# A change to a kernel

A Trainium2 kernel in raw Bass. Each change is traced through the code before it is run; then its result is given, and at the end why.

## The inputs

The reference program's inputs, by name, type and shape:

~~~text
x: float32 [1024, 128]
src: int32 [32768]
dst: int32 [32768]
edge_attr_64: float32 [32768, 64]
L0_gnn_mW1: float32 [320, 256]
L0_gnn_mb1: float32 [256]
L0_gnn_mW2: float32 [256, 256]
L0_gnn_mb2: float32 [256]
L0_gnn_mW3: float32 [256, 128]
L0_gnn_mb3: float32 [128]
L0_gnn_uW1: float32 [384, 256]
L0_gnn_ub1: float32 [256]
L0_gnn_uW2: float32 [256, 256]
L0_gnn_ub2: float32 [256]
L0_gnn_uW3: float32 [256, 128]
L0_gnn_ub3: float32 [128]
L1_gnn_W: float32 [128, 128]
L1_gnn_b: float32 [128]
~~~

## The kernel

This version passes the check below. Parts that the changes do not touch are left out, as marked.

~~~python
from contextlib import ExitStack
import concourse.bass as bass
from concourse import mybir
P = 128
ALU = mybir.AluOpType
ACT = mybir.ActivationFunctionType
F32 = mybir.dt.float32
F32R = mybir.dt.float32r
BF16 = mybir.dt.bfloat16
F16 = mybir.dt.float16
I32 = mybir.dt.int32
AX_X = mybir.AxisListType.X
LN_EPS = 1e-5
def gnn_preln_kernel(nc, x, src_cols, dst_cols, edge_attr_t, mW1, mb1, mW2, mb2_cols, mW3, mb3,
                     uW1, ub1_cols, uW2, ub2_cols, uW3, ub3, gcn_W, gcn_b, out):
    N, D = x.shape
    TILES = src_cols.shape[1]
    ED = edge_attr_t.shape[0]
    H = mW2.shape[0]
    NC = N // P
    KH = H // P
    GT = 4
    GE = GT * P
    GROUPS = TILES // GT
    HB = 512
    GB = 3
    NH = N // HB
    HC = NC // NH
    halves_by_m = [(n, m) for n in range(NH) for m in range(KH)]
    VT = 6
    NW = 64
    WD = N // NW
    WK = WD * NC
    PAIRS = NW // 2
    PD = 2 * WD
    PK = 2 * WK
    MORE = NW * TILES
    WARM = 12
    PAD = 2 * VT
    CAP = 4096
    PIECES = NC * NC
    HOT = 4
    PAIR_ATT = 32
    DR, DN, DP = 3, 342, 344
    IN_ROWS = (0, 2)
    DT = GT - 1
    assert D == P and 2 * ED == P and H == 2 * P and GROUPS % 2 == 0
    table_a = nc.dram_tensor("table_a", [N, H], F32).ap()
    table_b = nc.dram_tensor("table_b", [N, H], F32).ap()
    with ExitStack() as ctx:
        def sb(name, shape, dt=F32):
            return ctx.enter_context(nc.sbuf_tensor(name, shape, dt))
        def sem(name):
            return ctx.enter_context(nc.semaphore(name))
        bank = [ctx.enter_context(nc.psum_tensor(f"bank{i}", [P, HB], F32)) for i in range(8)]
# ... lines 56 to 65 left out
        x_sb = sb("x_sb", [P, NC, D])
# ... lines 67 to 79 left out
        ub3_all = sb("ub3_all", [P, D])
# ... lines 81 to 83 left out
        ident = sb("ident", [P, P])
# ... lines 85 to 91 left out
        root = sb("root", [P, 2, NC])
# ... lines 93 to 124 left out
        oh_low = sb("oh_low", [P, HOT, VT, P], BF16)
        oh_key = sb("oh_key", [P, HOT, VT, WK], BF16)
        ct_sb = sb("ct_sb", [P, NC, N])
        into_part = sb("into_part", [P, N])
        from_part = sb("from_part", [P, PAIRS, NC])
        deg_out = sb("deg_out", [P, NC])
        deg_in = sb("deg_in", [P, NC])
        cnt = sb("cnt", [P, NC])
        cb3 = sb("cb3", [P, NC, D])
        passes_f = sb("passes_f", [1, 2])
        passes_i = sb("passes_i", [1, 2], I32)
        zero_r = sb("zero_r", [1, P], F32R)
        mark = sb("mark", [1, 1])
# ... lines 138 to 152 left out
        ct_all = ct_sb[:, :, :].rearrange("p c n -> p (c n)")
# ... lines 154 to 156 left out
        xb_sb = x_sb
# ... lines 158 to 164 left out
        got = rows_sb[:, :].rearrange("p (b t s n) -> p b t s n", b=GB, t=GT, s=2)
# ... lines 166 to 175 left out
        ld_w = sem("ld_w")
        consts_pool = sem("consts_pool")
# ... lines 178 to 187 left out
        xb_ready = sem("xb_ready")
# ... lines 189 to 206 left out
        w_psum = sem("w_psum")
        w_out = sem("w_out")
# ... lines 209 to 212 left out
        ct_zero = sem("ct_zero")
        into_ready = sem("into_ready")
# ... lines 215 to 217 left out
        ga_done = [[sem(f"ga_done{b}_{j}") for j in range(GT)] for b in range(GB)]
        gb_done = [[sem(f"gb_done{b}_{j}") for j in range(GT)] for b in range(GB)]
        pair_added = sem("pair_added")
# ... lines 221 to 245 left out
        x1_ready = sem("x1_ready")
        var2_ready = sem("var2_ready")
        std2_ready = sem("std2_ready")
        h2n_ready = sem("h2n_ready")
        passes_ready = sem("passes_ready")
        zero_ready = sem("zero_ready")
        self_added = sem("self_added")
        ct_pass = sem("ct_pass")
        agg_pass = sem("agg_pass")
        h_part_hi = sem("h_part_hi")
        h_part_lo = sem("h_part_lo")
        agg_ready = sem("agg_ready")
        xw_psum = sem("xw_psum")
# ... lines 259 to 263 left out
        def exists(g):
            return not isinstance(g, int) or 0 <= g < GROUPS
        def wait(engine, semaphore, value):
            if not isinstance(value, int) or value > 0:
                engine.wait_ge(semaphore, value)
        FILL = 2
        def made_in(g):
            if g < FILL:
                return [2 * (g + 1), 2 * (g + 1) + 1]
            return [w for w in (g + 2 + FILL,) if w < NW]
        def counted_in(g):
            if 0 <= g <= FILL:
                return [2 * g, 2 * g + 1]
            return [w for w in (g + 1 + FILL,) if FILL < g and w < NW]
        def summed_in(g):
            pairs = [p for p in range(PAIRS) if 2 * p + 1 in counted_in(g - 1)]
            return pairs[0] if pairs else None
        LAST_SUM = NW - 1 - FILL
        FIRST = -2
        def is_first(g):
            return isinstance(g, int) and g == 0
        def run_groups(engine, group, start, after=None):
            for g in range(start, GROUPS + 1):
                group(g, g % 2, g // 2)
                if after and g in after:
                    after[g]()
        @block.sync
        def _(sp):
            for n in range(NH):
                sp.dma_start(x_sb[:, n * HC:(n + 1) * HC, :],
                             x[n * HB:(n + 1) * HB, :].rearrange("(c p) d -> p c d", p=P)).then_inc(ld_x[n], 16)
            sp.dma_start(w1_sb[:, :, :], mW1[0:2 * D, :].rearrange("(k p) n -> p k n", p=P)).then_inc(ld_w1, 16)
            sp.dma_start(u1_sb[:, :, :], uW1.rearrange("(k p) n -> p k n", p=P)).then_inc(ld_u, 16)
            sp.dma_start(w2_sb[:, :, :], mW2.rearrange("(k p) n -> p k n", p=P)).then_inc(ld_u, 16)
            sp.dma_start(dst_i, dst_cols).then_inc(ld_idx, 16)
            sp.dma_start(src_i, src_cols).then_inc(ld_idx, 16)
            sp.dma_start(b1_all[:, :], mb1.partition_broadcast(P)).then_inc(ld_b1, 16)
            loads = [
                (w1e_sb[0:ED, :], mW1[2 * D:2 * D + ED, :]),
                (w1e_sb[ED:P, :], mW1[2 * D:2 * D + ED, :]),
                (ub1_sb[:, :], ub1_cols),
                (b2_sb[:, :], mb2_cols),
                (w3_sb[:, :, :], mW3.rearrange("(k p) n -> p k n", p=P)),
                (b3_all[:, :], mb3.partition_broadcast(P)),
                (u2_sb[:, :, :], uW2.rearrange("(k p) n -> p k n", p=P)),
                (ub2_sb[:, :], ub2_cols),
                (u3_sb[:, :, :], uW3.rearrange("(k p) n -> p k n", p=P)),
                (ub3_all[:, :], ub3.partition_broadcast(P)),
                (gw_sb[:, :], gcn_W),
                (gb_all[:, :], gcn_b.partition_broadcast(P)),
            ]
            for to, frm in loads:
                sp.dma_start(to, frm).then_inc(ld_w, 16)
            def load_edges(g, b):
                cols = edge_attr_t[:, bass.ds(g * GE, GE)]
                sp.dma_start(e_raw[0:ED, b, :], cols).then_inc(e_loaded[b], 16)
                sp.dma_start(e_raw[ED:P, b, :], cols).then_inc(e_loaded[b], 16)
            load_edges(0, 0)
            load_edges(1, 1)
            for pair in range(NC // 2):
                sp.wait_ge(tab_a_ready, pair + 1)
                rows = slice(2 * pair * P, 2 * (pair + 1) * P)
                sp.dma_start(table_a[rows, :].rearrange("(c p) n -> p c n", p=P),
                             tab_sb[:, 2 * pair:2 * pair + 2, 0, :]).then_inc(tab_a_stored, 16)
            for pair in range(NC // 2):
                sp.wait_ge(tab_b_ready, pair + 1)
                rows = slice(2 * pair * P, 2 * (pair + 1) * P)
                sp.dma_start(table_b[rows, :].rearrange("(c p) n -> p c n", p=P),
                             tab_sb[:, 2 * pair:2 * pair + 2, 1, :]).then_inc(tab_b_stored, 16)
            for i in range(GROUPS // 2 - 1):
                for b in range(2):
                    sp.wait_ge(e_lo_ready, 2 * i + b + 1)
                    load_edges(2 * i + b + 2, b)
            for pair in range(NC // 2):
                sp.wait_ge(out_ready, pair + 1)
                rows = slice(2 * pair * P, 2 * (pair + 1) * P)
                sp.dma_start(out[rows, :].rearrange("(c p) d -> p c d", p=P),
                             o_sb[:, 2 * pair:2 * pair + 2, :]).then_inc(stored, 16)
            sp.wait_ge(stored, 16 * NC // 2)
        @block.gpsimd
        def _(pool):
            steps = [0]
            def step(ins):
                steps[0] += 1
                ins.then_inc(pool_step, 1)
                pool.wait_ge(pool_step, steps[0])
# ... lines 350 to 375 left out
            nc.gpsimd.tensor_tensor(w2_lo[:, :, :], w2_sb[:, :, :], w2_hi[:, :, :].bitcast(F32),
                                    ALU.subtract).then_inc(w_lo_ready, 1)
            pool.wait_ge(ld_idx, 32)
            pool.wait_ge(tab_a_stored, 16 * NC // 2)
            def gather_a(g, t):
                b, tile = g % GB, g * GT + t
                nc.gpsimd.indirect_dma_start(
                    got[:, b, t, 0, :], None, table_a,
                    bass.IndirectOffsetOnAxis(ap=ends_i[:, 0, tile:tile + 1], axis=0),
                ).then_inc(ga_done[b][t], 16)
            def gather_b(g, t):
                b, tile = g % GB, g * GT + t
                nc.gpsimd.indirect_dma_start(
                    got[:, b, t, 1, :], None, table_b,
                    bass.IndirectOffsetOnAxis(ap=ends_i[:, 1, tile:tile + 1], axis=0),
                ).then_inc(gb_done[b][t], 16)
            for t in range(GT):
                gather_a(0, t)
            pool.wait_ge(tab_b_stored, 16 * NC // 2)
            for t in range(GT):
                gather_b(0, t)
            for g in range(1, GROUPS):
                if g == 2:
                    pool.wait_ge(uh_psum, KH * NH)
                if g >= GB:
                    pool.wait_ge(z1t_psum, KH * (g - GB + 1))
                for t in range(GT):
                    gather_a(g, t)
                    gather_b(g, t)
            pool.wait_ge(ld_w, 16 * 12)
            nc.gpsimd.tensor_tensor(xb_sb[:, :, :], x_sb[:, :, :],
                                    ub3_all[:, :].unsqueeze(1).broadcast_to([P, NC, D]), ALU.add).then_inc(xb_ready, 1)
            pool.wait_ge(into_ready, 1)
            diagonal = ct_all[:, 0:(NC - 1) * (N + P)].rearrange("p (s n) -> p s n", n=N + P)[:, :, 0:P]
            nc.gpsimd.tensor_tensor(diagonal, diagonal, ident[:, :].unsqueeze(1).broadcast_to([P, NC - 1, P]), ALU.add)
            diagonal = ct_all[:, (NC - 1) * (N + P):NC * N]
            nc.gpsimd.tensor_tensor(diagonal, diagonal, ident[:, :], ALU.add).then_inc(self_added, 1)
        @block.tensor
        def _(pe):
            pe.wait_ge(consts_pool, 7)
            def turn_ends():
                pe.wait_ge(ends_ready, 1)
                for half in range(2):
                    mm = nc.tensor.transpose(bank[6][:, half * P:(half + 1) * P], dst_f[:, half * P:(half + 1) * P], ident[:, :])
                mm.then_inc(ends_turned, 1)
            def spread_ends():
                pe.wait_ge(end_mm_ready, 1)
                for which in range(2):
                    for half in range(2):
                        col = end_mm[:, half, which:which + 1].broadcast_to([P, NW])
                        mm = nc.tensor.matmul(bank[7][0:NW, (2 * which + half) * P:(2 * which + half + 1) * P], col,
                                              ident[:, :], start=(which == 0 and half == 0), stop=True,
                                              skip_group_check=True)
                mm.then_inc(end_mm_psum, 1)
            def turn_starts():
                pe.wait_ge(lo_ready, 1)
                nc.tensor.matmul(bank[6][0:1, 0:NW], lo_c[:, :], ident[0:NW, 0:NW], start=True, stop=True,
                                 skip_group_check=True)
                nc.tensor.matmul(bank[6][0:1, NW:2 * NW], more_c[:, :], upto[:, :], start=False, stop=True,
                                 skip_group_check=True).then_inc(lo_psum, 1)
            def keep_busy(times):
                for _ in range(times):
                    nc.tensor.matmul(bank[5][:, 0:P], ident[:, :], ident[:, :], start=True, stop=True)
# ... lines 439 to 489 left out
            def first_layer(g, b, n, k):
# ... lines 491 to 498 left out
                for t in range(GT):
                    if k == 0 and t % 2 == 0:
                        pe.wait_ge(pair_added, 2 * g + (t // 2 + 1))
                    mm = nc.tensor.matmul(z1t_bank[k][:, t * P:(t + 1) * P], got[:, g % GB, t, 0, part], ident[:, :],
                                          start=False, stop=True, is_transpose=True, skip_group_check=True)
                mm.then_inc(z1t_psum, 1)
            def second_layer(g, b, m):
                if m == 0:
                    pe.wait_ge(h1_lo_ready, 2 * g + 2)
                wait(pe, h2_ready, 2 * g + m - 1)
                parts = [(w, a, k) for w, a in ((w2_hi, h1_hi), (w2_lo, h1_hi), (w2_hi, h1_lo)) for k in range(KH)]
                for n, (w, a, k) in enumerate(parts):
                    mm = nc.tensor.matmul(z2_bank[m][:, :], w[:, k, m * P:(m + 1) * P], a[:, b, k, :],
                                          start=(n == 0), stop=(n == len(parts) - 1))
                mm.then_inc(z2_psum, 1)
            def messages(g):
                pe.wait_ge(h2_ready, 2 * g + 2)
                wait(pe, m_lo_ready, g)
                for t in range(GT):
                    for k in range(KH):
                        mm = nc.tensor.matmul(msg_bank[:, t * D:(t + 1) * D], h2_sb[:, k, t * P:(t + 1) * P],
                                              w3_sb[:, k, :], start=(t == 0 and k == 0), stop=(k == KH - 1),
                                              skip_group_check=True)
                mm.then_inc(m_psum, 1)
            def wait_incidence(g, t):
                if t < DT:
                    pe.wait_ge(inc_ready, DT * g + (t + 1))
                else:
                    pe.wait_ge(last_inc_ready, g + 1)
            def scatter(g, b, t):
                if t == 0:
                    pe.wait_ge(m_lo_ready, g + 1)
                wait_incidence(g, t)
                for part in (m_hi, m_lo):
                    for n in range(NH):
                        mm = nc.tensor.matmul(acc_bank[n][:, :], part[:, b, t, :], inc[:, t, n * HB:(n + 1) * HB],
                                              start=(is_first(g) and t == 0 and part is m_hi), stop=False,
                                              skip_group_check=True)
                mm.then_inc(scattered, 1)
            def count_window(w):
                pe.wait_ge(w_hot, w + 1)
                if w % 2 == 0:
                    wait(pe, w_out, w // 2 - 1)
                at = (w // 2) % 2 * PK + w % 2 * WK
                for j in range(VT):
                    mm = nc.tensor.matmul(bank[2][:, at:at + WK], oh_low[:, w % HOT, j, :], oh_key[:, w % HOT, j, :],
                                          start=(j == 0), stop=(j == VT - 1), skip_group_check=True)
                mm.then_inc(w_psum, 1)
            def more_windows():
                visits = pe.value_load(rows_i[0:1, 2 * NW - 1:2 * NW], min_val=1, max_val=MORE)
                with pe.Fori(0, visits) as v:
                    pe.wait_ge(more_hot, v + 1)
                    nc.tensor.matmul(bank[2][:, 0:WK], oh_low[:, 0, 0, :], oh_key[:, 0, 0, :],
                                     start=True, stop=True, skip_group_check=True).then_inc(more_psum, 1)
            def count_ends():
                pe.wait_ge(into_ready, 1)
                for c in range(NC):
                    mm = nc.tensor.matmul(bank[2][:, HB // 2 + HC * 4 + c:HB // 2 + HC * 4 + c + 1], into_part[:, c * P:(c + 1) * P], ones_col[:, :],
                                          start=(c == 0), stop=True, skip_group_check=True)
                mm.then_inc(into_psum, 1)
            def add_bias_of_sums():
                pe.wait_ge(cb3_ready, 1)
                for c in range(NC):
                    nc.tensor.matmul(acc_bank[c // 4][:, (c % 4) * P:(c % 4 + 1) * P], cb3[:, c, :], ident[:, :],
                                     start=False, stop=False, is_transpose=True, skip_group_check=True)
            def last_scatter(g, b):
                pe.wait_ge(m_lo_ready, g + 1)
                for n in range(NH):
                    for t in range(GT):
                        if n == 0:
                            wait_incidence(g, t)
                        for part in (m_hi, m_lo):
                            mm = nc.tensor.matmul(acc_bank[n][:, :], part[:, b, t, :], inc[:, t, n * HB:(n + 1) * HB],
                                                  start=False, stop=(t == GT - 1 and part is m_lo),
                                                  skip_group_check=True)
                    mm.then_inc(sums_ready, 1)
# ... lines 575 to 611 left out
            def update_second(n, m):
                if m == 0:
                    pe.wait_ge(u1_ready, KH * (n + 1))
                for kk in range(KH):
                    mm = nc.tensor.matmul(u2_bank[n][m][:, :], u2_sb[:, kk, m * P:(m + 1) * P],
                                          uh_sb[:, kk, n * HB:(n + 1) * HB], start=(kk == 0), stop=(kk == KH - 1))
                mm.then_inc(u2_psum, 1)
            def update_third(n):
                pe.wait_ge(u2_ready, KH * (n + 1))
                for c in range(n * HC, (n + 1) * HC):
                    for kk in range(KH):
                        mm = nc.tensor.matmul(u3_bank[n][:, (c % HC) * D:(c % HC + 1) * D],
                                              u_a[:, kk, c * P:(c + 1) * P], u3_sb[:, kk, :],
                                              start=(kk == 0 and c % HC == 0), stop=(kk == KH - 1), skip_group_check=True)
                mm.then_inc(u3_psum, 1)
# ... lines 627 to 632 left out
            def times_w(n):
                pe.wait_ge(agg_ready, n + 1)
                for c in range(n * HC, (n + 1) * HC):
                    mm = nc.tensor.matmul(xw_bank[c // 2][:, (c % 2) * D:(c % 2 + 1) * D], agg_sb[:, c * P:(c + 1) * P],
                                          gw_sb[:, :], start=(c % 2 == 0), stop=True, skip_group_check=True)
                    if c % 2:
                        mm.then_inc(xw_psum, 1)
# ... lines 640 to 661 left out
        def _(act):
# ... lines 663 to 670 left out
            nc.scalar.activation(u_node[:, 1, :], u1_sb[:, 2, :], ACT.Copy, scale=-1.0).then_inc(u_node_ready, 1)
            nc.scalar.copy(w2_hi[:, :, :], w2_sb[:, :, :]).then_inc(w_hi_ready, 1)
            for n in range(NH):
                act.wait_ge(ht_psum, n + 1)
                nc.scalar.activation(h_hi[:, n * HB:(n + 1) * HB], bank[n][:, :], ACT.Relu).then_inc(h_hi_ready, 1)
            for pair in range(NC // 2):
                act.wait_ge(tab_psum, pair + 1)
                nc.scalar.copy(tab_sb[:, 2 * pair:2 * pair + 2, 0, :],
                               tab_bank[pair][:, :].rearrange("p (c n) -> p c n", c=2)).then_inc(tab_a_ready, 1)
            def clear_counts(chunks):
                for c in chunks:
                    nc.scalar.activation(ct_sb[:, c, :], iota_h[:, 0:N], ACT.Copy, scale=0.0).then_inc(ct_zero, 1)
            act.wait_ge(dve_step, 2)
            clear_counts(range(0, NC - 2))
            def relu_first(g, b, k):
                act.wait_ge(z1t_psum, KH * g + k + 1)
                wait(act, z2_psum, 2 * g - 2)
                nc.scalar.activation(h1_hi[:, b, k, :], z1t_bank[k][:, :], ACT.Relu).then_inc(h1_hi_ready, 1)
            def relu_second(g, m):
                act.wait_ge(z2_psum, 2 * g + m + 1)
                wait(act, m_psum, g)
                nc.scalar.activation(h2_sb[:, m, :], z2_bank[m][:, :], ACT.Relu, bias=b2_sb[:, m:m + 1]).then_inc(h2_ready, 1)
            def distance(g, t):
                if t < DT:
                    wait(act, inc_ready, DT * (g - 1) + t + 1)
                else:
                    wait(act, last_inc_ready, g)
                to, of = dist[:, t, 0:N], iota_h[:, 0:N]
                if t in IN_ROWS:
                    to = dist[:, t, :].rearrange("p (r n) -> p r n", r=DR)[:, :, 0:DN]
                    of = iota_h[:, :].rearrange("p (r n) -> p r n", r=DR)
                nc.scalar.activation(to, of, ACT.Abs,
                                     bias=neg_mid[:, bass.ds(g * GT + t, 1)]).then_inc(dist_ready, 1)
            def last_gap(g):
                act.wait_ge(dist_ready, GT * g + GT)
                nc.scalar.activation(dist[:, DT, 0:N], dist[:, DT, 0:N], ACT.Abs,
                                     bias=neg_gap[:, bass.ds(g * GT + DT, 1)]).then_inc(gap_ready, 1)
            def last_incidence(g):
                act.wait_ge(gap_ready, g + 1)
                wait(act, scattered, GT * g)
                tile = bass.ds(g * GT + DT, 1)
                nc.scalar.activation(inc[:, DT, 0:N], dist[:, DT, 0:N], ACT.Relu, bias=times[:, tile],
                                     scale=neg_times[:, tile]).then_inc(last_inc_ready, 1)
            def high_messages(g, b):
                act.wait_ge(m_psum, g + 1)
                wait(act, scattered, GT * (g - 1))
                nc.scalar.copy(m_hi[:, b, :, :].rearrange("p t d -> p (t d)"), msg_bank[:, :]).then_inc(m_hi_ready, 1)
            def round_edges(g, b, n):
                act.wait_ge(e_loaded[b], 32 * (n + 1))
                wait(act, z1t_psum, KH * (g - 2) + 1)
                nc.scalar.copy(e_parts[:, b, :], e_raw[:, b, :]).then_inc(e_hi_ready, 1)
            def group(g, b, i):
                now, nxt, past = exists(g), exists(g + 1), exists(g - 1)
# ... lines 724 to 727 left out
                if now:
                    relu_second(g, 0)
                if past:
                    distance(g - 1, 3)
                if now:
                    relu_second(g, 1)
                if past:
                    last_gap(g - 1)
                if nxt:
                    relu_first(g + 1, 1 - b, 0)
                if past:
                    last_incidence(g - 1)
                if nxt:
                    relu_first(g + 1, 1 - b, 1)
                if now:
                    distance(g, 0)
                    high_messages(g, b)
                    distance(g, 1)
            act.wait_ge(ld_w, 16 * 12)
            for k in range(KH * NH):
                m, n = k // NH, k % NH
                act.wait_ge(uh_psum, k + 1)
                nc.scalar.activation(uh_sb[:, m, n * HB:(n + 1) * HB], bank[k % 2][:, :], ACT.Identity,
                                     bias=ub1_sb[:, m:m + 1]).then_inc(uh_ready, 1)
            clear_counts(range(NC - 2, NC))
            nc.scalar.copy(w1e_hi[:, :], w1e_sb[:, :]).then_inc(w1e_hi_ready, 1)
            round_edges(0, 0, 0)
            act.wait_ge(mids_ready, 1)
            run_groups(act, group, FIRST + 1)
            act.wait_ge(sums_ready, 1)
            nc.scalar.copy(sum_t[:, 0:HB], acc_bank[0][:, :]).then_inc(sum_ready[0], 1)
            for k, (n, m) in enumerate(halves_by_m):
                act.wait_ge(u1_added, k + 1)
# ... lines 761 to 766 left out
            for n in range(NH):
                half = slice(n * HC, (n + 1) * HC)
                act.wait_ge(var2_ready, n + 1)
                nc.scalar.activation(root[:, :, half], root[:, :, half], ACT.Sqrt).then_inc(std2_ready, 1)
                act.wait_ge(h2n_ready, n + 1)
                nc.scalar.activation(m_hi[:, n, :, :], h_sb[:, half, :], ACT.Relu).then_inc(h_part_hi, 1)
            nc.scalar.activation(gelu_1[:, :], ones_col[0:1, :], ACT.Gelu)
            act.wait_ge(passes_ready, 1)
            passes = act.value_load(passes_i[0:1, 0:1], min_val=1, max_val=2)
            act.wait_ge(agg_pass, passes + 1)
            for n in range(NH):
                nc.scalar.copy(agg_sb[:, n * HB:(n + 1) * HB], agg_bank[n][:, :]).then_inc(agg_ready, 1)
            for pair in range(NC // 2):
                part = slice(2 * pair, 2 * pair + 2)
# ... lines 781 to 783 left out
        def _(dve):
            steps = [0]
            def step(ins):
                steps[0] += 1
                ins.then_inc(dve_step, 1)
            def settle():
                dve.wait_ge(dve_step, steps[0])
            def row_stats(rows, chunks, ready):
                for c in chunks:
                    step(nc.vector.bn_stats(stats[:, c, :], rows[:, c, :]))
                settle()
                for c in chunks:
                    step(nc.vector.bn_aggr(mv[:, c, :], stats[:, c, :]))
                settle()
                part = slice(chunks[0], chunks[-1] + 1)
                nc.vector.tensor_scalar(root[:, 0, part], mv[:, part, 1], LN_EPS, None, ALU.add).then_inc(ready, 1)
            def normalise(rows, chunks, final):
                part = slice(chunks[0], chunks[-1] + 1)
                step(nc.vector.reciprocal(inv_root[:, 0, part], root[:, 0, part]))
                settle()
                for c in chunks:
                    hh = nc.vector.tensor_scalar(h_sb[:, c, :], rows[:, c, :], mv[:, c, 0:1], rstd[:, c:c + 1],
                                                 ALU.subtract, ALU.mult)
                hh.then_inc(final, 1)
# ... lines 808 to 842 left out
            for pair in range(NC // 2):
                dve.wait_ge(tab_psum, NC // 2 + pair + 1)
                nc.vector.tensor_tensor(tab_sb[:, 2 * pair:2 * pair + 2, 1, :],
                                        tab_bank[pair][:, :].rearrange("p (c n) -> p c n", c=2),
                                        b1_all[:, :].unsqueeze(1).broadcast_to([P, 2, H]), ALU.add).then_inc(tab_b_ready, 1)
            def low_edges(g, b):
                dve.wait_ge(e_hi_ready, g + 1)
                nc.vector.tensor_tensor(e_parts[ED:P, b, :], e_raw[ED:P, b, :], e_parts[ED:P, b, :].bitcast(F32),
                                        ALU.subtract).then_inc(e_lo_ready, 1)
            def low_first(g, b, k):
                dve.wait_ge(h1_hi_ready, KH * g + k + 1)
                nc.vector.scalar_tensor_tensor(h1_lo[:, b, k, :], z1t_bank[k][:, :], 0.0,
                                               h1_hi[:, b, k, :].bitcast(F32), ALU.max,
                                               ALU.subtract).then_inc(h1_lo_ready, 1)
            def low_messages(g, b):
                dve.wait_ge(m_hi_ready, g + 1)
                nc.vector.tensor_tensor(m_lo[:, b, :, :].rearrange("p t d -> p (t d)"), msg_bank[:, :],
                                        m_hi[:, b, :, :].rearrange("p t d -> p (t d)").bitcast(F32),
                                        ALU.subtract).then_inc(m_lo_ready, 1)
            def incidence(g, t):
                dve.wait_ge(dist_ready, GT * g + (t + 1))
                wait(dve, scattered, GT * g + (t - 3))
                tile = bass.ds(g * GT + t, 1)
                to, of = inc[:, t, 0:N], dist[:, t, 0:N]
                if t in IN_ROWS:
                    to = inc[:, t, :].rearrange("p (r n) -> p r n", r=DR)
                    of = dist[:, t, :].rearrange("p (r n) -> p r n", r=DR)[:, :, 0:DN]
                nc.vector.tensor_scalar(to, of, half_gap[:, tile], times[:, tile],
                                        ALU.is_equal, ALU.mult).then_inc(inc_ready, 1)
            def group(g, b, i):
                now, nxt, past = exists(g), exists(g + 1), exists(g - 1)
                makes = made_in(g)
                steady = makes and g >= FILL
                if steady:
                    w = makes[0]
                    tile0 = window_tile(w)
                    one_hots(w, tile0, (0, 1))
                if past:
                    incidence(g - 1, 1)
                if nxt:
                    add_pairs(g + 1)
                if steady:
                    one_hots(w, tile0, (2,))
                if past:
                    incidence(g - 1, 2)
                if exists(g + 2):
                    low_edges(g + 2, b)
                if nxt:
                    low_first(g + 1, 1 - b, 0)
                if steady:
                    one_hots(w, tile0, (3,))
                if nxt:
                    low_first(g + 1, 1 - b, 1)
                if steady:
                    one_hots(w, tile0, (4, 5))
                if now:
                    incidence(g, 0)
                    low_messages(g, b)
                if not steady:
                    for w in makes:
                        one_hots(w, window_tile(w), range(VT))
                pair = summed_in(g)
                if pair is not None:
                    pair_out(pair)
            def add_pairs(g):
                b, n = g % GB, g // GB
                for half in range(2):
                    tiles = slice(2 * half, 2 * half + 2)
                    for t in (2 * half, 2 * half + 1):
                        dve.wait_ge(ga_done[b][t], 16 * (n + 1))
                        dve.wait_ge(gb_done[b][t], 16 * (n + 1))
                    nc.vector.tensor_tensor(got[:, b, tiles, 0, :], got[:, b, tiles, 0, :], got[:, b, tiles, 1, :],
                                            ALU.add).then_inc(pair_added, 1)
            def window_tile(w):
                return dve.value_load(rows_i[0:1, bass.ds(w, 1)], min_val=0, max_val=TILES - 1)
            def one_hot(slot, j, tile, base):
                nc.vector.tensor_scalar(oh_low[:, slot, j, :], iota_h[:, 0:P], low_f[:, bass.ds(tile, 1)], None, ALU.is_equal)
                return nc.vector.tensor_scalar(oh_key[:, slot, j, :], iota_h[:, 0:WK], key_f[:, bass.ds(tile, 1)], base,
                                               ALU.subtract, ALU.is_equal)
            def one_hots(w, tile0, tiles):
                if tiles[0] == 0:
                    wait(dve, w_psum, w - HOT + 1)
                base = minus_base[:, bass.ds(w, 1)]
                for j in tiles:
                    hot = one_hot(w % HOT, j, tile0 + j, base)
                    if j == VT - 1:
                        hot.then_inc(w_hot, 1)
            def pair_out(p):
                dve.wait_ge(w_psum, 2 * p + 2)
                counts = ct_sb[:, :, bass.ds(p * PD, PD)]
                found = bank[2][:, p % 2 * PK:(p % 2 + 1) * PK].rearrange("p (d a) -> p a d", a=NC)
                nc.vector.tensor_tensor(counts, counts, found, ALU.add).then_inc(w_out, 1)
                dve.wait_ge(w_out, p + 1)
                nc.vector.tensor_reduce(into_part[:, bass.ds(p * PD, PD)], counts.rearrange("p a d -> p d a"),
                                        AX_X, ALU.add)
                nc.vector.tensor_reduce(from_part[:, bass.ds(p, 1), :].rearrange("p w a -> p (w a)"), counts,
                                        AX_X, ALU.add).then_inc(w_sums, 1)
            def more_windows():
                dve.wait_ge(ct_zero, NC)
                lo_row, until_row = rows_f[:, 0, :], rows_f[:, 1, :]
                which, began, first, number = [pick_f[:, k:k + 1] for k in range(4)]
                done = [0]
                def then(ins):
                    done[0] += 1
                    ins.then_inc(more_step, 1)
                STEPS = 11
                counts = bank[2][:, 0:WK]
                visits = dve.value_load(rows_i[0:1, 2 * NW - 1:2 * NW], min_val=1, max_val=MORE)
                with dve.Fori(0, visits) as v:
                    then(nc.vector.tensor_scalar(over_f[:, 0, :], until_row, visit_f[:, :], None, ALU.is_le))
                    dve.wait_ge(more_step, v * STEPS + done[0])
                    then(nc.vector.tensor_reduce(which, over_f[:, 0, :], AX_X, ALU.add))
                    then(nc.vector.tensor_tensor(over_f[:, 1, :], over_f[:, 0, :], until_row, ALU.mult))
                    dve.wait_ge(more_step, v * STEPS + done[0])
                    then(nc.vector.tensor_reduce(began, over_f[:, 1, :], AX_X, ALU.max))
                    then(nc.vector.scalar_tensor_tensor(over_f[:, 0, :], w_row[:, :], which, lo_row, ALU.is_equal, ALU.mult))
                    dve.wait_ge(more_step, v * STEPS + done[0])
                    then(nc.vector.tensor_reduce(first, over_f[:, 0, :], AX_X, ALU.add))
                    then(nc.vector.tensor_scalar(number, visit_f[:, :], began, float(VT), ALU.subtract, ALU.add))
                    dve.wait_ge(more_step, v * STEPS + done[0])
                    then(nc.vector.tensor_copy(more_i[:, 0:1], which))
                    then(nc.vector.tensor_tensor(more_i[:, 1:2], first, number, ALU.add))
                    dve.wait_ge(more_step, v * STEPS + done[0])
                    then(nc.vector.tensor_scalar(visit_f[:, :], visit_f[:, :], 1.0, None, ALU.add))
                    w = dve.value_load(more_i[0:1, 0:1], min_val=0, max_val=NW - 1)
                    tile = dve.value_load(more_i[0:1, 1:2], min_val=0, max_val=TILES + VT)
                    one_hot(0, 0, tile, minus_base[:, bass.ds(w, 1)]).then_inc(more_hot, 1)
                    dve.wait_ge(more_psum, v + 1)
                    to = ct_sb[:, :, bass.ds(w * WD, WD)]
                    then(nc.vector.tensor_tensor(to, to, counts.rearrange("p (d a) -> p a d", a=NC), ALU.add))
                    dve.wait_ge(more_step, v * STEPS + done[0])
                assert done[0] == STEPS
            def sum_counts():
                dve.wait_ge(w_sums, PAIRS)
                nc.vector.tensor_reduce(deg_out[:, :], from_part[:, :, :].rearrange("p w a -> p a w"),
                                        AX_X, ALU.add).then_inc(into_ready, 1)
            def count_passes():
                step(nc.vector.tensor_scalar(passes_f[:, 0:1], rows_i[:, 2 * NW - 1:2 * NW], float(P),
                                             float(VT * P + CAP), ALU.mult, ALU.add))
                settle()
                step(nc.vector.tensor_scalar(passes_f[:, 0:1], passes_f[:, 0:1], float(2 * CAP) - 0.5, None, ALU.is_gt))
                settle()
                step(nc.vector.tensor_scalar(passes_i[:, 0:1], passes_f[:, 0:1], 1.0, None, ALU.add))
                nc.vector.tensor_scalar(passes_i[:, 1:2], passes_f[:, 0:1], float(PIECES - 1), 1.0, ALU.mult,
                                        ALU.add).then_inc(passes_ready, 1)
            def degrees():
                dve.wait_ge(into_psum, 1)
                step(nc.vector.tensor_copy(deg_in[:, :], bank[2][:, HB // 2 + HC * 4:HB // 2 + HC * 4 + NC]))
                settle()
                step(nc.vector.tensor_scalar(root[:, 1, :], deg_in[:, :], 1.0, None, ALU.add))
                dve.wait_ge(into_ready, 1)
                step(nc.vector.tensor_tensor(cnt[:, :], deg_in[:, :], deg_out[:, :], ALU.add))
                settle()
                nc.vector.tensor_tensor(cb3[:, :, :], b3_all[:, :].unsqueeze(1).broadcast_to([P, NC, D]),
                                        cnt[:, :].unsqueeze(2).broadcast_to([P, NC, D]), ALU.mult).then_inc(cb3_ready, 1)
            dve.wait_ge(end_mm_psum, 1)
            first, last = bank[7][0:NW, 0:TILES], bank[7][0:NW, TILES:2 * TILES]
            step(nc.vector.tensor_scalar(in_w[:, 0, :], first, node_0[:, :], float(WD - 1), ALU.subtract, ALU.is_le))
# ... lines 1001 to 1020 left out
            settle()
            nc.vector.tensor_tensor(more_c[:, :], more_c[:, :], ident[0:NW, NW - 1:NW], ALU.add).then_inc(lo_ready, 1)
            def middles():
                step(nc.vector.tensor_tensor(neg_mid[:, :], src_f[:, 0:TILES], dst_f[:, 0:TILES], ALU.add))
# ... lines 1025 to 1050 left out
            def round_counts(chunks):
                for c in chunks:
                    rounded = nc.vector.tensor_copy(ct_r[:, c * N:(c + 1) * N], ct_sb[:, c, :])
                return rounded
            def rest_of_counts():
                dve.wait_ge(agg_pass, 2)
                pieces = dve.value_load(passes_i[0:1, 1:2], min_val=1, max_val=PIECES)
                with dve.Fori(0, pieces) as u:
                    part = bass.ds(u * P, P)
                    nc.vector.tensor_tensor(ct_r[:, part], ct_all[:, part], ct_r[:, part].bitcast(F32), ALU.subtract)
                nc.vector.memset(mark[:, :], 0.0).then_inc(ct_pass, 1)
            dve.wait_ge(self_added, 1)
            dve.wait_ge(z2_psum, KH * GROUPS)
            round_counts(range(HC, NC))
            nc.vector.tensor_scalar(zero_r[:, :], iota_h[0:1, 0:P], 0.0, None, ALU.mult).then_inc(zero_ready, 1)
            dve.wait_ge(sums_ready, 2)
            nc.vector.tensor_copy(sum_t[:, HB:N], acc_bank[1][:, :]).then_inc(sum_ready[1], 1)
            for k, (n, m) in enumerate(halves_by_m):
                dve.wait_ge(u1_psum, k + 1)
                nc.vector.tensor_tensor(uh_sb[:, m, n * HB:(n + 1) * HB], u1_bank[n][m][:, :],
                                        uh_sb[:, m, n * HB:(n + 1) * HB], ALU.add).then_inc(u1_added, 1)
            round_counts(range(HC)).then_inc(ct_pass, 1)
            chunks_of = [range(n * HC, (n + 1) * HC) for n in range(NH)]
            def residual(n):
                half = slice(n * HC, (n + 1) * HC)
                dve.wait_ge(u3_psum, n + 1)
                step(nc.vector.tensor_tensor(x1_sb[:, half, :].rearrange("p c d -> p (c d)"), u3_bank[n][:, :],
                                             xb_sb[:, half, :].rearrange("p c d -> p (c d)"), ALU.add))
            dve.wait_ge(xb_ready, 1)
            def low_part(n):
                half = slice(n * HC, (n + 1) * HC)
                dve.wait_ge(h_part_hi, n + 1)
                nc.vector.scalar_tensor_tensor(m_lo[:, n, :, :], h_sb[:, half, :], 0.0, m_hi[:, n, :, :].bitcast(F32),
                                               ALU.max, ALU.subtract).then_inc(h_part_lo, 1)
# ... lines 1085 to 1102 left out
            def before_gelu(pair):
                dve.wait_ge(xw_psum, pair + 1)
                for c in (2 * pair, 2 * pair + 1):
                    pre = nc.vector.scalar_tensor_tensor(o_sb[:, c, :], xw_bank[pair][:, (c % 2) * D:(c % 2 + 1) * D],
                                                         dinv[:, c:c + 1], gb_all[:, :], ALU.mult, ALU.add)
                pre.then_inc(pre_ready, 1)
            def after_gelu(pair):
                part = slice(2 * pair, 2 * pair + 2)
                dve.wait_ge(gelu_ready, pair + 1)
                nc.vector.tensor_tensor(o_sb[:, part, :], o_sb[:, part, :], x1_sb[:, part, :],
                                        ALU.add).then_inc(out_ready, 1)
# ... lines 1114 to 1118 left out
def kernel(**inputs):
# ... lines 1120 to 1123 left out
    tiles = a["src"].shape[0] // P
    def columns(v, n):
        return np.ascontiguousarray(v.reshape(-1, n).T)
    def row(v):
        return np.ascontiguousarray(v.reshape(1, -1))
    L = "L0_gnn_"
# ... lines 1130 to 1144 left out
    args = [nc.dram_tensor(k, list(v.shape), mybir.dt.from_np(v.dtype), kind="ExternalInput").ap()
            for k, v in arrays.items()]
    out = nc.dram_tensor("out", list(a["x"].shape), F32, kind="ExternalOutput").ap()
# ... lines 1148 to 1151 left out
~~~

## The check

Each version is built for the chip and then run in the instruction-level simulator with its race detector on. The run must end, and the outputs must be finite and agree with the reference within bounds. A version can fail by a data race, a semaphore race, a deadlock, NaN or inf, wrong values, a read of memory that it has not written, or a refusal by the build. The simulator fills memory that was never written with NaN and refuses most reads of bytes that still belong to an earlier tile.

## Change 1, to the kernel above

~~~diff
--- before.py
+++ after.py
@@ -42,7 +42,7 @@
     HOT = 4
     PAIR_ATT = 32
     DR, DN, DP = 3, 342, 344
-    IN_ROWS = (0, 2)
+    IN_ROWS = (0, 1, 2)
     DT = GT - 1
     assert D == P and 2 * ED == P and H == 2 * P and GROUPS % 2 == 0
     table_a = nc.dram_tensor("table_a", [N, H], F32).ap()
@@ -128,7 +128,6 @@
         into_part = sb("into_part", [P, N])
         from_part = sb("from_part", [P, PAIRS, NC])
         deg_out = sb("deg_out", [P, NC])
-        deg_in = sb("deg_in", [P, NC])
         cnt = sb("cnt", [P, NC])
         cb3 = sb("cb3", [P, NC, D])
         passes_f = sb("passes_f", [1, 2])
@@ -249,7 +248,6 @@
         h2n_ready = sem("h2n_ready")
         passes_ready = sem("passes_ready")
         zero_ready = sem("zero_ready")
-        self_added = sem("self_added")
         ct_pass = sem("ct_pass")
         agg_pass = sem("agg_pass")
         h_part_hi = sem("h_part_hi")
@@ -402,14 +400,6 @@
                 for t in range(GT):
                     gather_a(g, t)
                     gather_b(g, t)
-            pool.wait_ge(ld_w, 16 * 12)
-            nc.gpsimd.tensor_tensor(xb_sb[:, :, :], x_sb[:, :, :],
-                                    ub3_all[:, :].unsqueeze(1).broadcast_to([P, NC, D]), ALU.add).then_inc(xb_ready, 1)
-            pool.wait_ge(into_ready, 1)
-            diagonal = ct_all[:, 0:(NC - 1) * (N + P)].rearrange("p (s n) -> p s n", n=N + P)[:, :, 0:P]
-            nc.gpsimd.tensor_tensor(diagonal, diagonal, ident[:, :].unsqueeze(1).broadcast_to([P, NC - 1, P]), ALU.add)
-            diagonal = ct_all[:, (NC - 1) * (N + P):NC * N]
-            nc.gpsimd.tensor_tensor(diagonal, diagonal, ident[:, :], ALU.add).then_inc(self_added, 1)
         @block.tensor
         def _(pe):
             pe.wait_ge(consts_pool, 7)
@@ -521,7 +511,7 @@
                                               skip_group_check=True)
                 mm.then_inc(m_psum, 1)
             def wait_incidence(g, t):
-                if t < DT:
+                if t < DT or g == GROUPS - 1:
                     pe.wait_ge(inc_ready, DT * g + (t + 1))
                 else:
                     pe.wait_ge(last_inc_ready, g + 1)
@@ -696,7 +686,7 @@
                 else:
                     wait(act, last_inc_ready, g)
                 to, of = dist[:, t, 0:N], iota_h[:, 0:N]
-                if t in IN_ROWS:
+                if t in IN_ROWS and g < GROUPS - 1:
                     to = dist[:, t, :].rearrange("p (r n) -> p r n", r=DR)[:, :, 0:DN]
                     of = iota_h[:, :].rearrange("p (r n) -> p r n", r=DR)
                 nc.scalar.activation(to, of, ACT.Abs,
@@ -731,11 +721,11 @@
                     distance(g - 1, 3)
                 if now:
                     relu_second(g, 1)
-                if past:
+                if past and now:
                     last_gap(g - 1)
                 if nxt:
                     relu_first(g + 1, 1 - b, 0)
-                if past:
+                if past and now:
                     last_incidence(g - 1)
                 if nxt:
                     relu_first(g + 1, 1 - b, 1)
@@ -750,6 +740,11 @@
                 nc.scalar.activation(uh_sb[:, m, n * HB:(n + 1) * HB], bank[k % 2][:, :], ACT.Identity,
                                      bias=ub1_sb[:, m:m + 1]).then_inc(uh_ready, 1)
             clear_counts(range(NC - 2, NC))
+            act.wait_ge(ct_zero, NC)
+            act.wait_ge(consts_pool, 7)
+            diagonal = ct_all[:, 0:(NC - 1) * (N + P)].rearrange("p (s n) -> p s n", n=N + P)[:, :, 0:P]
+            nc.scalar.copy(diagonal, ident[:, :].unsqueeze(1).broadcast_to([P, NC - 1, P])).then_inc(ct_zero, 1)
+            nc.scalar.copy(ct_all[:, (NC - 1) * (N + P):NC * N], ident[:, :]).then_inc(ct_zero, 1)
             nc.scalar.copy(w1e_hi[:, :], w1e_sb[:, :]).then_inc(w1e_hi_ready, 1)
             round_edges(0, 0, 0)
             act.wait_ge(mids_ready, 1)
@@ -864,7 +859,7 @@
                 wait(dve, scattered, GT * g + (t - 3))
                 tile = bass.ds(g * GT + t, 1)
                 to, of = inc[:, t, 0:N], dist[:, t, 0:N]
-                if t in IN_ROWS:
+                if t in IN_ROWS and g < GROUPS - 1:
                     to = inc[:, t, :].rearrange("p (r n) -> p r n", r=DR)
                     of = dist[:, t, :].rearrange("p (r n) -> p r n", r=DR)[:, :, 0:DN]
                 nc.vector.tensor_scalar(to, of, half_gap[:, tile], times[:, tile],
@@ -873,46 +868,58 @@
                 now, nxt, past = exists(g), exists(g + 1), exists(g - 1)
                 makes = made_in(g)
                 steady = makes and g >= FILL
+                pair = summed_in(g)
                 if steady:
                     w = makes[0]
                     tile0 = window_tile(w)
-                    one_hots(w, tile0, (0, 1))
+                    one_hots(w, tile0, (0,))
+                if nxt:
+                    add_pair(g + 1, 0)
                 if past:
                     incidence(g - 1, 1)
                 if nxt:
-                    add_pairs(g + 1)
-                if steady:
-                    one_hots(w, tile0, (2,))
+                    add_pair(g + 1, 1)
                 if past:
                     incidence(g - 1, 2)
+                if steady:
+                    one_hots(w, tile0, (1,))
+                if nxt:
+                    low_first(g + 1, 1 - b, 0)
                 if exists(g + 2):
                     low_edges(g + 2, b)
                 if nxt:
-                    low_first(g + 1, 1 - b, 0)
+                    low_first(g + 1, 1 - b, 1)
+                if steady:
+                    one_hots(w, tile0, (2,))
+                if pair is not None:
+                    pair_out(pair)
                 if steady:
                     one_hots(w, tile0, (3,))
-                if nxt:
-                    low_first(g + 1, 1 - b, 1)
+                if now:
+                    incidence(g, 0)
                 if steady:
                     one_hots(w, tile0, (4, 5))
                 if now:
-                    incidence(g, 0)
                     low_messages(g, b)
                 if not steady:
                     for w in makes:
                         one_hots(w, window_tile(w), range(VT))
-                pair = summed_in(g)
-                if pair is not None:
-                    pair_out(pair)
-            def add_pairs(g):
+                if g == 0:
+                    biased_rows()
+                if g == GROUPS:
+                    incidence(g - 1, 3)
+            def biased_rows():
+                dve.wait_ge(ld_w, 16 * 12)
+                nc.vector.tensor_tensor(xb_sb[:, :, :], x_sb[:, :, :],
+                                        ub3_all[:, :].unsqueeze(1).broadcast_to([P, NC, D]), ALU.add).then_inc(xb_ready, 1)
+            def add_pair(g, half):
                 b, n = g % GB, g // GB
-                for half in range(2):
-                    tiles = slice(2 * half, 2 * half + 2)
-                    for t in (2 * half, 2 * half + 1):
-                        dve.wait_ge(ga_done[b][t], 16 * (n + 1))
-                        dve.wait_ge(gb_done[b][t], 16 * (n + 1))
-                    nc.vector.tensor_tensor(got[:, b, tiles, 0, :], got[:, b, tiles, 0, :], got[:, b, tiles, 1, :],
-                                            ALU.add).then_inc(pair_added, 1)
+                tiles = slice(2 * half, 2 * half + 2)
+                for t in (2 * half, 2 * half + 1):
+                    dve.wait_ge(ga_done[b][t], 16 * (n + 1))
+                    dve.wait_ge(gb_done[b][t], 16 * (n + 1))
+                nc.vector.tensor_tensor(got[:, b, tiles, 0, :], got[:, b, tiles, 0, :], got[:, b, tiles, 1, :],
+                                        ALU.add).then_inc(pair_added, 1)
             def window_tile(w):
                 return dve.value_load(rows_i[0:1, bass.ds(w, 1)], min_val=0, max_val=TILES - 1)
             def one_hot(slot, j, tile, base):
@@ -938,7 +945,7 @@
                 nc.vector.tensor_reduce(from_part[:, bass.ds(p, 1), :].rearrange("p w a -> p (w a)"), counts,
                                         AX_X, ALU.add).then_inc(w_sums, 1)
             def more_windows():
-                dve.wait_ge(ct_zero, NC)
+                dve.wait_ge(ct_zero, NC + 2)
                 lo_row, until_row = rows_f[:, 0, :], rows_f[:, 1, :]
                 which, began, first, number = [pick_f[:, k:k + 1] for k in range(4)]
                 done = [0]
@@ -987,11 +994,10 @@
                                         ALU.add).then_inc(passes_ready, 1)
             def degrees():
                 dve.wait_ge(into_psum, 1)
-                step(nc.vector.tensor_copy(deg_in[:, :], bank[2][:, HB // 2 + HC * 4:HB // 2 + HC * 4 + NC]))
-                settle()
-                step(nc.vector.tensor_scalar(root[:, 1, :], deg_in[:, :], 1.0, None, ALU.add))
+                step(nc.vector.tensor_copy(root[:, 1, :], bank[2][:, HB // 2 + HC * 4:HB // 2 + HC * 4 + NC]))
                 dve.wait_ge(into_ready, 1)
-                step(nc.vector.tensor_tensor(cnt[:, :], deg_in[:, :], deg_out[:, :], ALU.add))
+                settle()
+                step(nc.vector.scalar_tensor_tensor(cnt[:, :], root[:, 1, :], -2.0, deg_out[:, :], ALU.add, ALU.add))
                 settle()
                 nc.vector.tensor_tensor(cb3[:, :, :], b3_all[:, :].unsqueeze(1).broadcast_to([P, NC, D]),
                                         cnt[:, :].unsqueeze(2).broadcast_to([P, NC, D]), ALU.mult).then_inc(cb3_ready, 1)
@@ -1059,7 +1065,7 @@
                     part = bass.ds(u * P, P)
                     nc.vector.tensor_tensor(ct_r[:, part], ct_all[:, part], ct_r[:, part].bitcast(F32), ALU.subtract)
                 nc.vector.memset(mark[:, :], 0.0).then_inc(ct_pass, 1)
-            dve.wait_ge(self_added, 1)
+            dve.wait_ge(w_out, PAIRS)
             dve.wait_ge(z2_psum, KH * GROUPS)
             round_counts(range(HC, NC))
             nc.vector.tensor_scalar(zero_r[:, :], iota_h[0:1, 0:P], 0.0, None, ALU.mult).then_inc(zero_ready, 1)
~~~

### Trace

1. The diff in order.
- `IN_ROWS` gains 1: tile 1 of `dist` and `inc` takes the three-row view.
- `deg_in` and `self_added` are removed.
- Pool loses the bias add into `xb_sb` and two identity adds on the diagonal of `ct_sb`.
- `wait_incidence` uses `inc_ready` for tile 3 of the last group.
- `distance` and `incidence` use flat views in the last group.
- ACT skips `last_gap` and `last_incidence` at g = GROUPS.
- ACT writes `ident` on the diagonal of `ct_sb`, two more `ct_zero`.
- DVE `group` is reordered, `add_pairs` is split, and `biased_rows` and `incidence(g - 1, 3)` are added.
- `more_windows` waits `NC + 2`.
- `degrees` copies into `root` and folds -2.0 into `cnt`.
- The wait before `round_counts` becomes `w_out >= PAIRS`.

2. Sizes. The two halves of P in `dst_f`, and `bank[7]` holding 2·TILES columns of 512, fit TILES = 256 and GROUPS = 64. N = 1024 and NC = 8 fit `HB = 512` with WD = 16, WK = 128, PK = 256. These are taken as the worked numbers.

3. Tile 1 in rows. Does slot 1 have the width? `inc[:, t, :].rearrange(... r=DR)` takes all columns of a slot, and slots 0 and 2 of the same tensors already take it: 3·342 = 1026 for `inc`, 3·344 = 1032 for `dist`. Slot 1 has the same extent. ACT writes columns 0..341 of each row; DVE reads exactly those and writes 1026 contiguous ones. PE reads 0:1024. No unwritten padding is read.

4. Do writer and reader agree on the view in the last group? `distance(63, t)` and `incidence(63, t)` both test `g < GROUPS - 1` with their own g. `incidence(g - 1, 1)` in group 64 passes 63, so it is flat, as is `distance(63, 1)`. Group 62 is in rows on both sides. The slot changes layout only after `wait(act, inc_ready, DT * (g - 1) + t + 1)`: for g = 63, t = 1 that is 188, the increment of `incidence(62, 1)`. Agreed.

5. Last tile, counts. `inc_ready` gets three per group: 189 after group 62, then tiles 0, 1, 2 give 192, and `incidence(63, 3)` gives 193. PE waits `DT * 63 + 4` = 193. All increments come from DVE, which the Trainium skill calls strict FIFO, so the thresholds are unambiguous.

6. Could that tile hang? `distance(63, 3)` waits `last_inc_ready` 63. `last_incidence(62)` runs in ACT group 63, where `past and now` is true, giving 63. It raises `dist_ready` to 256, and DVE waits GT·63 + 4 = 256. DVE also waits `scattered` 252, the end of `scatter(62, 3)`, which precedes `last_scatter`. That same wait protects `inc[:, 3]`: PE read it after ACT's `last_inc_ready` 63, so ACT's old write, PE's read and DVE's write are chained. No cycle appears.

7. Value of that tile. ACT formed times·relu(1 − ||i − mid| − gap|); DVE forms times where |i − mid| equals `half_gap`. These agree if the difference is an integer, as mid and gap share their half. `middles` is partly left out, so whether `half_gap` is filled for column 4g + 3 is not printed; the index is in the same TILES range as `times` and `neg_gap`.

8. Diagonal by ACT. The first seven blocks start at c·1152, that is row c, column 128c; 7·1152 = 8064 and the last is 8064:8192. Input and output are fp32 SBUF, with a step-0 middle dim on the input, legal as a pattern. `act.wait_ge(ct_zero, NC)` orders the clears first, `consts_pool` 7 orders `ident`. The waits at 8 and 10 both see increments of ACT alone, and the later two come after the wait at 8.

9. Does DVE add into `ct_sb` before the diagonal lands? The printed gate is `dve.wait_ge(ct_zero, NC + 2)` in `more_windows`. Its additions have to be in `ct_sb` when `pair_out` forms the sums, so it belongs before the groups; the call line is left out. With that order every later DVE access is behind 10. ACT reaches the copies after `uh_psum`, not after anything printed that needs `more_windows`.

10. Degrees now. `into_part` carries +1 for column d in partition d mod 128, so the PE sum is deg_in + 1, exactly what `root[:, 1, :]` held. `from_part` carries +1 per (p, chunk), so `deg_out` is one too large. `cnt` = (in + 1) − 2 + (out + 1) = in + out. The operand order matches the other `scalar_tensor_tensor` calls. The Trainium skill warns that DVE's drain does not make a same-engine read after write safe; `settle()` stands between the copy into `root` and the read. The later `Sqrt` is behind `var2_ready`, raised by DVE after this. Values close.

11. `round_counts`. What did `self_added` imply besides the diagonal? All pair sums and Pool's bias add. The last `pair_out` raises `w_out` to 32 = PAIRS and the new wait sees it; the diagonal lies behind step 9; `z2_psum >= 128` still covers the second layer's reads of `h1_hi` and `h1_lo`. `degrees` keeps its own `into_ready` wait.

12. `biased_rows`. It writes `x_sb` in place in DVE group 0. `ld_w` 192 comes from loads issued by SP before its first wait, so no cycle. The row statistics read `x_sb` earlier on DVE. `residual` follows `xb_ready`. Hidden readers of `x_sb` on another engine cannot be judged; h is in `h_sb` by then.

13. DVE reorder: `low_first(g + 1, 0)` before `low_edges(g + 2)`. It needs relu of group g + 1, whose edges were lowered in DVE group g − 1. `round_edges(g + 2)` waits only z1t of group g. `first_layer` and PE's `group` are partly left out, but no printed wait makes group g + 1 depend on the edges of g + 2.

14. `pair_out` earlier. At g = 5 it takes pair 3, windows 6 and 7, waiting `w_psum` 8. Window 7 belongs to `counted_in(4)` and was made in DVE group 3. Producers in groups up to g − 1, and `incidence(g - 1, 1)` and `(g - 1, 2)`, precede it on DVE. `count_window(8)` waits `w_out` 3, that is pair 2, so pair 3's half is not overwritten. PE may write the other half of `bank[2]` meanwhile; the earlier position of the read changes no wait there, and `count_window(10)`, which reuses nothing of pair 3's half until pair 5, is held by `w_out`. Pair 31 is taken at g = 61 = LAST_SUM, still before any call after that group.

15. `add_pair` halves raise `pair_added` 2g + 1 then 2g + 2 in order, matching PE's waits. `one_hots(w, tile0, (0,))` still makes the slot wait; (1,), (2,), (3,), (4, 5) follow and `w_hot` rises at j = 5 only.

16. Weighing. Counts, degree arithmetic and layouts close. The riskiest new access is DVE's accumulation onto ACT's diagonal, closed by `dve.wait_ge(ct_zero, NC + 2)`; next is `incidence(63, 3)`, closed by `dist_ready` 256 and `scattered` 252. What remains is in unseen lines, chiefly `half_gap` and PE's group order. The forecast is a pass.

Verdict before the run: it passes the check (chance of passing: 85 in 100).

### Result

The version failed with a data race.

~~~text
PsumBankConflict: PSUM bank conflict (core 0): DVE READ(bank2) and the earlier PE WRITE(bank2) both use PSUM bank 2, partitions 0-31, and nothing orders them: the earlier instruction is PE instruction #212 and engine DVE is only synchronized with PE instructions through #200.
Prior Instruction I-2189 :  PE Matmult out=[dt.float32@bank2_set+384:[[512, 128], [1, 128]]] in=[dt.bfloat16@oh_key_set+2944:[[3072, 128], [1, 128]], dt.bfloat16@oh_low_set+2944:[[3072, 128], [1, 128]]] start_tensor_calc=False stop_tensor_calc=True tile_size=(128, 128) tile_position=(0, 0)  update:S[w_psum]++1
Current Instruction I-9235 : DVE TensorTensor wait:S[w_psum]>=2 out=[dt.float32@ct_sb_set:[[8192, 128], [1024, 8], [1, 32]]] in=[dt.float32@ct_sb_set:[[8192, 128], [1024, 8], [1, 32]], dt.float32@bank2_set:[[512, 128], [1, 8], [8, 32]]] op=AluOpType.add  update:S[w_out]++1
~~~

## Trying a fix

DVE's I-9235, `pair_out(0)`, waits only for `w_psum` 2. PE's I-2189 writes columns 384 to 511 of bank 2: window 3, j = 5, PE #212. DVE knows PE only through #200, twelve instructions back, which equals windows 2 and 3 at `VT` = 6 each. The halves are disjoint, but the bank conflicts; step 14 dismissed that concurrency. In group 1 PE counts windows 2 and 3, while the moved `pair_out(pair)` precedes `low_messages(g, b)`. Later groups repeat it, as with window 8 against pair 3. The old position followed `m_hi_ready`, hence `m_psum`, behind that group's counts (likely; PE's `group` is left out). The read can again follow them: placing it directly after `low_messages` reuses that chain and adds no semaphore threshold.

~~~diff
--- before.py
+++ after.py
@@ -892,6 +892,4 @@
                 if steady:
                     one_hots(w, tile0, (2,))
-                if pair is not None:
-                    pair_out(pair)
                 if steady:
                     one_hots(w, tile0, (3,))
@@ -902,4 +900,6 @@
                 if now:
                     low_messages(g, b)
+                if pair is not None:
+                    pair_out(pair)
                 if not steady:
                     for w in makes:
~~~

After `low_messages(g, b)`, DVE has seen PE past the group's windows. Writes of the next group likely stay behind `add_pair(g + 2, ...)`, which DVE issues after this read, as before the change. Windows 4 and 5 are made after `pair_out(0)`, which needs neither, so no cycle arises. No count changes. The remaining risk is a second fault that this early failure hid, chiefly `incidence(63, 3)` or the biased rows. Chance of passing: 85 in 100.

The patched version passed the check.

The pass confirms that `pair_out` placed after `low_messages(g, b)` satisfies the race detector; the patched version was not run on a chip. The patch cures the fault with an existing wait chain. It gives up only the early position of `pair_out`. That the counts precede `messages(g)` on PE, and that the next group's writes stay behind `add_pair`, were guesses at the left-out `group` of PE. No other printed place needs the same mend.

## Why change 1 failed

The deciding rule goes by bank and quadrant, not by address: the Trainium skill's page on PSUM reports that a TensorE write beside a VectorE read raises `PSUM_COLLISION` even at disjoint columns, mostly with wrong data read. Before the change, `low_messages` ahead of the read likely supplied the order. On a chip the fault needs the two accesses to overlap in time.

The trace in hindsight. Step 14 went wrong. It saw the pair, "PE may write the other half of `bank[2]` meanwhile", and let it pass because no wait there had changed. It tested only overwriting, while the overlap itself is forbidden for one bank and quadrant.

It also never asked what the old position supplied: `dve.wait_ge(m_hi_ready, g + 1)` in `low_messages` leads through `act.wait_ge(m_psum, g + 1)` to PE's `messages(g)`. Tracing the first pair would have shown `w // 2 - 1` equal to zero for window 2, so that no wait on `w_out` is issued. The step began at pair 3, where `count_window(8)` waits for 3, which covers pairs 0 to 2 only and so leaves pair 3 open too.

Step 16 ranked other accesses riskier. Step 13's "waits only z1t" is also inexact, without bearing on this fault: `round_edges` waits for `e_loaded[b]` as well.

To carry over. When an access to PSUM is moved earlier on its queue, list the waits it used to follow and check that it is still ordered against every access by another engine to the same bank and quadrant, whatever the columns, starting with the first trips where a computed threshold is zero and its wait vanishes.
